# A change to a kernel

A Trainium2 kernel in raw Bass. Each change is traced through the code before it is run; then its result is given, and at the end why.

## The inputs

From the reference program:

~~~python
kernel_name = 'mk_prb_d1_jaxref_r4_eb16c9'
_drawn_inputs = setup_inputs
def setup_inputs(seed: int=0):
    np.random.seed(seed)
    _w = jnp.asarray
    def _L0_attn_setup():
        import jax, jax.numpy as jnp
        import numpy as np
        D_MODEL = 256
        STATE_DIM = 64
        BATCH = 4
        SEQ_LEN = 1024
        key = jax.random.key(seed)
        k_u, k_B, k_C = jax.random.split(key, 3)
        u = jax.random.normal(k_u, (BATCH, SEQ_LEN, D_MODEL), dtype=jnp.float32)
        log_lambda = jnp.linspace(2.94, 4.6, STATE_DIM, dtype=jnp.float32)
        B_w = jax.random.normal(k_B, (STATE_DIM, D_MODEL), dtype=jnp.float32) / np.sqrt(D_MODEL)
        C_w = jax.random.normal(k_C, (D_MODEL, STATE_DIM), dtype=jnp.float32) / np.sqrt(STATE_DIM)
        D = jnp.ones((D_MODEL,), dtype=jnp.float32)
        return {'u': u, 'log_lambda': log_lambda, 'B_w': B_w, 'C_w': C_w, 'D': D}
    _L0_attn_in = _L0_attn_setup()
    def _L0_ffn_setup():
        import jax, jax.numpy as jnp
        import numpy as np
        B, S, D, E, F = (4, 512, 256, 8, 1024)
        MIN_CAPACITY = 4
        def _make_waff():
            g = D // E
            scale = E / D
            w = np.zeros((E, D), np.float32)
            for i in range(E):
                w[i, i * g:(i + 1) * g] = scale
            return jnp.asarray(w)
        key = jax.random.key(seed)
        ks = jax.random.split(key, 6)
        inputs = jax.random.normal(ks[0], (B, S, D), dtype=jnp.float32)
        W1 = jax.random.normal(ks[1], (E, D, F), dtype=jnp.float32) * (1.0 / np.sqrt(D))
        b1 = jnp.zeros((E, F), dtype=jnp.float32)
        W2 = jax.random.normal(ks[2], (E, F, D), dtype=jnp.float32) * (1.0 / np.sqrt(F))
        b2 = jnp.zeros((E, D), dtype=jnp.float32)
        return {'inputs': inputs, 'waff': _make_waff(), 'W1': W1, 'b1': b1, 'W2': W2, 'b2': b2, 'affinity_threshold': jnp.float32(0.5)}
    _L0_ffn_in = _L0_ffn_setup()
    _d = {'L0_attn_u': _L0_attn_in['u'], 'L0_attn_log_lambda': _L0_attn_in['log_lambda'], 'L0_attn_B_w': _L0_attn_in['B_w'], 'L0_attn_C_w': _L0_attn_in['C_w'], 'L0_attn_D': _L0_attn_in['D'], 'L0_ffn_waff': _L0_ffn_in['waff'], 'L0_ffn_W1': _L0_ffn_in['W1'], 'L0_ffn_b1': _L0_ffn_in['b1'], 'L0_ffn_W2': _L0_ffn_in['W2'], 'L0_ffn_b2': _L0_ffn_in['b2'], 'L0_ffn_affinity_threshold': _L0_ffn_in['affinity_threshold']}
    _x0 = _d['L0_attn_u']
    _d['L0_attn_u'] = jax.random.normal(jax.random.fold_in(jax.random.key(seed), 1), (16, 512, 256), dtype=_x0.dtype)
    del _x0
    return _d
def setup_inputs(seed=0):
    import zlib
    import numpy as np
    out = dict(_drawn_inputs(seed))
    spreads = {'L0_attn_D': (1.0, 0.2), 'L0_ffn_b1': (0.0, 0.302), 'L0_ffn_b2': (0.0, 0.1)}
    factors = {}
    for name, (base, spread) in spreads.items():
        noise = np.random.default_rng([zlib.crc32(name.encode()), seed]).standard_normal(out[name].shape)
        drawn = base * np.exp(spread * noise) if base else spread * noise
        out[name] = jnp.asarray(drawn.astype(out[name].dtype))
    for name, factor in factors.items():
        out[name] = (out[name] * factor).astype(out[name].dtype)
    return out
~~~

## The kernel

This version passes the check below. Parts that the changes do not touch are left out, as marked.

~~~python
import concourse.bass as bass
from concourse import mybir
from contextlib import ExitStack
F32 = mybir.dt.float32
F16 = mybir.dt.float16
I32 = mybir.dt.int32
ACT = mybir.ActivationFunctionType
ALU = mybir.AluOpType
AX = mybir.AxisListType
RMAX = bass.bass_isa.ReduceOp.max
P = 128
def moe_ssm_kernel(nc, u, log_lambda, B_w, C_w, D_w, waff, W1, b1, W2, b2, threshold, out, xn_dram, base_dram, num_dram):
    B, S, D = u.shape
    N = B_w.shape[0]
    E, _, F = W1.shape
    Q = S // P
    T = B * Q
    TOKENS = B * S
    K = D // P
    C = F // P
    W = 2 * P
    NT = TOKENS // W + E - 1
    NS = 2 * NT
    PAIRS = B // 2
    UW = K * F
    assert N == 64 and B * E == P and K * F == C * D
# ... lines 27 to 30 left out
    xn_q = xn_dram.rearrange("(b q p) d -> b p q d", p=P, q=Q)
    base_q = base_dram.rearrange("(b q p) d -> b p q d", p=P, q=Q)
# ... lines 33 to 36 left out
    with ExitStack() as ctx:
# ... lines 38 to 43 left out
        whi = sb("whi", 2 * E * UW, F16)
        wlo = sb("wlo", 2 * E * UW, F16)
        ring = sb("ring", 4 * UW)
        work = sb("work", 10 * Q * D)
        ident = sb("ident", P)
        ones = sb("ones", P)
        iota_f = sb("iota_f", P)
# ... lines 51 to 57 left out
        b1t = sb("b1t", E * C)
        lam = sb("lam", 4)
        small = sb("small", 64)
        lam_c = lam[:, 3:4]
        newt = sb("newt", 2 * Q)
        stats = sb("stats", 2 * Q * 6)
        exp_w = sb("exp_w", 2 * E, I32)
        exp_h = sb("exp_h", E, I32)
        tmp_i = sb("tmp_i", 2 * E, I32)
        wnorm = sb("wnorm", E)
        thr_bc = sb("thr_bc", 1)
        mv_s = sb("mv_s", 2 * 4 * Q)
        rstd_s = sb("rstd_s", 2 * 2 * Q)
        ve_s = sb("ve_s", 2 * 2 * Q)
        ratio_all = sb("ratio_all", T)
# ... lines 73 to 78 left out
        idx_x = sb("idx_x", 8, I32)
        idx_b = sb("idx_b", 8, I32)
        bits = sb("bits", 8, I32)
        search = sb("search", 8)
        cnt = sb("cnt", 8)
        mv = [part_(mv_s, n * 4 * Q, 4 * Q) for n in range(2)]
        rstd = [part_(rstd_s, n * 2 * Q, 2 * Q) for n in range(2)]
        ve = [part_(ve_s, n * 2 * Q, 2 * Q) for n in range(2)]
        def part(t, off, n):
            return t[:, off:off + n]
        QD = Q * D
        xb = [part(work, n * QD, QD).rearrange("p (q d) -> p q d", q=Q) for n in range(4)]
        xnb = [part(work, (4 + n) * QD, QD).rearrange("p (q d) -> p q d", q=Q) for n in range(2)]
        xnt = [part(work, (6 + n) * QD, QD).rearrange("p (k s) -> p k s", k=K) for n in range(2)]
        hs = [part(work, 8 * QD + n * S, S) for n in range(2)]
        dxn = part(work, 9 * QD, QD).rearrange("p (q d) -> p q d", q=Q)
        iota_i = part(work, 9 * QD + 3 * D, P).bitcast(I32)
        num_rows = part(work, 6 * QD, S)
        idx_all = part(work, 9 * QD + P, NS).bitcast(I32)
        mask_slot = part(work, 9 * QD + P + NS, NS)
        tile_expert = part(work, 9 * QD + P + 2 * NS, NT).bitcast(I32)
# ... lines 100 to 105 stand in the diff
        st_w = hs[1][0:E, 0:D]
        st_b1 = dxn.rearrange("p q d -> p (q d)")[0:E * C, D:D + P]
        st_b2 = hs[1][0:E, D:2 * D]
        watsq = dxn.rearrange("p q d -> p (q d)")[:, 2 * D:2 * D + K * E]
        TE = T * E
# ... lines 111 to 127 stand in the diff
        h32 = part(ring, E * D, HW)
        hpar = [part(ring, E * D + HW, HW), part(work, 12 * D, HW)]
        hhi = [x[:, 0:HW // 2].bitcast(F16) for x in hpar]
        hlo = [x[:, HW // 2:HW].bitcast(F16) for x in hpar]
        bg, og, yr = [[part(work, (2 * m + n) * 2 * D, 2 * D) for n in range(2)] for m in range(3)]
        o = E * D + 2 * HW
        xg = [part(ring, o + n * 2 * D, 2 * D) for n in range(2)]
        xhi, xlo = [[part(ring, o + 4 * D + (2 * m + n) * D, D).bitcast(F16).rearrange("p (k t) -> p k t", k=K)
# ... lines 136 to 152 left out
        CQ = C // 4
        QW = CQ * W
        ps_x = [ps_s, ps_g]
        ps_o = [ps_bu, ps_num]
        s = {n: sem(n) for n in (
# ... lines 158 to 160 left out
            "dx_ok", "base_ok", "xn_out0", "xn_out1", "base_out0", "base_out1", "base_out2", "base_out3",
            "wsum_ok", "wmax_ok", "wscale_ok", "whi_ok", "wlo_ok",
            "dve_chain", "r_pool", "b1_max", "b1_bound", "xnorm_ok", "xroot_ok", "gelu_ok", "gb_ok",
            "g_pe", "g_out", "aff_used", "aff_ok", "aff_t", "oh_ok", "tri_ok", "counts_ok", "z_ok", "exp_ok", "search",
            "key_hi_ok", "hi_found", "key_lo_ok", "lo_found", "e_ok", "tile_no_ok", "planes_ok", "inverse_ok", "idx_ok",
# ... lines 166 to 172 stand in the diff
        xn_out = [s[f"xn_out{n}"] for n in range(2)]
        base_out = [s[f"base_out{n}"] for n in range(4)]
        def wait(eng, sm, v):
            if not (isinstance(v, int) and v <= 0):
# ... lines 177 to 181 left out
        def _(sp):
# ... lines 183 to 198 left out
            def rows_out(bat, n):
# ... lines 200 to 202 left out
                sp.dma_start(xn_q[bass.ds(b, 1)].rearrange("a p q d -> (a p) q d"), xnb[n % 2]).then_inc(xn_out[n % 2], 16)
            def base_rows_out(bat, n):
# ... lines 205 to 207 left out
                sp.dma_start(base_q[bass.ds(b, 1)].rearrange("a p q d -> (a p) q d"), xb[n]).then_inc(base_out[n], 16)
            def rows_in(bat, n, left):
# ... lines 210 to 212 left out
                sp.dma_start(xb[n], u_q[bass.ds(b, 1)].rearrange("a p q d -> (a p) q d")).then_inc(x_in[n], 16)
            def num_out(bat, h):
# ... lines 215 to 217 left out
                sp.dma_start(num_q[bass.ds(b, 1)].rearrange("a e s -> (a e) s"), hs[h][N:NE, :]).then_inc(s[f"num_out{h}"], 16)
            def weights_in(e, w, cut_before):
# ... lines 220 to 222 left out
                src = (w1_v if w == 0 else w2_v)[bass.ds(e_, 1)].rearrange("a p k f -> (a p) k f")
                sp.dma_start(raw[n].rearrange("p (k f) -> p k f", k=K if w == 0 else C), src).then_inc(w_in[n], 16)
            def turn(i, last=False):
                for pr in range(2):
# ... lines 227 to 233 left out
                    if last and pr == 1:
# ... lines 235 to 237 left out
                        sp.dma_start(num_rows, num_dram).then_inc(s["num_back"], 16)
# ... lines 239 to 244 left out
            with sp.Fori(1, PAIRS // 2 - 1) as i:
                turn(i)
            turn(PAIRS // 2 - 1, last=True)
        @block.gpsimd
        def _(pool):
            g = nc.gpsimd
            link_n = [0]
            def link(ins):
                link_n[0] += 1
                ins.then_inc(s["r_pool"], 1)
                pool.wait_ge(s["r_pool"], link_n[0])
            link(g.memset(ident[:], 1.0))
            link(g.affine_select(out=ident[:], in_=ident[:], compare_op=ALU.is_equal, fill=0.0, base=0,
                                 pattern=[[-1, P]], channel_multiplier=1))
            link(g.memset(ones[:], 1.0))
            link(g.iota(iota_i[:], [[1, P]], base=0, channel_multiplier=0))
            link(g.tensor_copy(iota_f[:], iota_i[:]))
            link(g.iota(iota_i[:, 0:1], [[0, 1]], base=1, channel_multiplier=1))
            g.tensor_copy(pcol[:, 0:1], iota_i[:, 0:1]).then_inc(s["consts"], 1)
            pool.wait_ge(s["consts"], 1)
            def gate(before):
                wait(pool, s["gates"], before)
                g.tensor_tensor(cnt[:, 5:6], ones[:, 0:1], ones[:, 0:1], ALU.add).then_inc(s["gates"], 1)
# ... lines 268 to 271 left out
            def turn(i, last=False):
                for pr in range(2):
                    for h in range(2):
# ... lines 275 to 278 left out
                        g.tensor_tensor(dxn, xnb[h], d_bc[:].rearrange("p (a d) -> p a d", a=1).to_broadcast([P, Q, D]),
# ... lines 280 to 288 left out
            g.partition_all_reduce(small[:, 56:64], small[:, 48:56], P, RMAX).then_inc(s["b1_bound"], 1)
# ... lines 290 to 292 left out
            with pool.Fori(1, PAIRS // 2 - 1) as i:
                turn(i)
            turn(PAIRS // 2 - 1, last=True)
            gx, gb, sc = [s["gx0"], s["gx1"]], [s["gb0"], s["gb1"]], [s["sc0"], s["sc1"]]
            for n in range(2):
                pool.wait_ge(xn_out[n], 16 * (B // 2))
            for n in range(4):
                pool.wait_ge(base_out[n], 16 * (B // 4))
# ... lines 301 to 318 stand in the diff
            def step(m, r, gate_no):
                t_out, t_base = m - 5, m - 3
                if is_tile(m):
                    wait(pool, s["f_xt"], m - 1)
                    gate(gate_no)
                    g.tensor_copy(idx_x[:, 2 * r:2 * r + 2], idx_all[:, bass.ds(m * 2, 2)]).then_inc(s["ix"], 1)
# ... lines 325 to 327 left out
                    for h in range(2):
                        g.indirect_dma_start(out=xg[r % 2][:, h * D:(h + 1) * D], out_offset=None, in_=xn_dram,
                                             in_offset=bass.IndirectOffsetOnAxis(
# ... lines 331 to 337 left out
                if isinstance(m, int) and m == 3:
                    pool.wait_ge(s["mtok_ok"], 1)
                    g.tensor_tensor(e16, e16, mtok.rearrange("p (t a) -> p t a", a=1).to_broadcast([P, T, NS]),
                                    ALU.mult).then_inc(s["kept_e_ok"], 1)
                    pool.wait_ge(s["mask_ok"], 1)
                    for p in range(2):
                        g.memset(bg[p], 0.0).then_inc(s["cleared"], 1)
                    pool.wait_ge(s["cleared"], 4)
                if is_tile(t_base):
                    g.tensor_copy(idx_b[:, 2 * rb:2 * rb + 2], idx_all[:, bass.ds(t_base * 2, 2)]).then_inc(s["ib"], 1)
                if is_tile(t_out):
                    ro = (r + 3) % 4
                    for h in range(2):
                        g.indirect_dma_start(out=out_rows,
                                             out_offset=bass.IndirectOffsetOnAxis(
# ... lines 353 to 355 left out
                if is_tile(t_base):
# ... lines 357 to 359 left out
                    for h in range(2):
                        g.indirect_dma_start(out=bg[rb % 2][:, h * D:(h + 1) * D], out_offset=None, in_=base_dram,
                                             in_offset=bass.IndirectOffsetOnAxis(
# ... lines 363 to 365 left out
            gates = B
            for m in range(8):
                gates = step(m, m % 4, gates)
            with pool.Fori(2, NT // 4) as i:
                for r in range(4):
                    step(i * 4 + r, r, i * 16 + (gates - 32 + 4 * r))
            gates += 4 * (NT // 4 * 4 - 8)
            for m in range(NT // 4 * 4, NT + 5):
                gates = step(m, m % 4, gates)
# ... lines 375 to 377 left out
        def _(act):
            a = nc.scalar
            def wload(e, w, slot):
                v = (w1_v if w == 0 else w2_v)[bass.ds(e, 1)].rearrange("a p k f -> (a p) k f")
                dst = raw[slot].rearrange("p (k f) -> p k f", k=K if w == 0 else C)
# ... lines 383 to 390 left out
            a.activation(small[:, 0:E], ps_g[:, 0:E], ACT.Sqrt).then_inc(s["act_const"], 1)
            def deviation(pair, pr):
                act.wait_ge(s["stats"], pair + 1)
                a.activation(rstd[pr], ve[pr], ACT.Sqrt).then_inc(s["std"], 1)
            def high_parts(pair, pr):
                act.wait_ge(s["wscale_ok"], pair + 1)
                for w in range(2):
                    uu = pair * 2 + w
                    a.activation(whi[:, bass.ds(uu * UW, UW)], raw[2 * pr + w], ACT.Copy,
                                 scale=scale_w[:, bass.ds(uu, 1)]).then_inc(s["whi_ok"], 1)
            def weight_sums(pair, pr, loads):
                for w in range(2):
                    n = 2 * pr + w
                    act.wait_ge(w_in[n], loads)
                    a.activation(whi[:, bass.ds((pair * 2 + w) * UW, UW)], raw[n], ACT.Abs,
                                 accum_out=wsum[:, n:n + 1]).then_inc(s["wsum_ok"], 1)
            def turn(i, first=False, last=False):
                for pr in range(2):
# ... lines 409 to 411 left out
                    for h in range(2):
                        for k in range(K):
                            m = (2 * pr + h) * K + k
                            act.wait_ge(s["xt_ok"], i * (4 * K) + (m + 1))
                            if not (first and pr == 0):
                                act.wait_ge(s["bu_ok"], i * 4 + (2 * pr + h - 1))
                            a.copy(xnt[h][:, k, :], ps_t[:, k * S:(k + 1) * S]).then_inc(s["xt_out"], 1)
                    if first and pr == 0:
# ... lines 420 to 425 stand in the diff
                            act.wait_ge(s[f"num_out{h}"], i * 32 + 16 * pr)
                        a.copy(hs[h][N:NE, :], bu_bank[h][N:NE, :]).then_inc(s["num_ok"], 1)
                    if not (last and pr == 1):
                        deviation(pair + 1, 1 - pr)
            deviation(0, 0)
            weight_sums(0, 0, 16)
            turn(0, first=True)
# ... lines 433 to 440 stand in the diff
            bias, total, above, shift = [search[:, n:n + 1] for n in range(4)]
            chain = [0]
            def then(ins):
                chain[0] += 1
# ... lines 445 to 454 left out
            act.wait_ge(s["key_hi_ok"], 1)
            find(key_hi, 14, s["hi_found"])
            act.wait_ge(s["key_lo_ok"], 1)
            find(key_hi, 16, s["lo_found"])
            def split_x(j, p):
# ... lines 460 to 462 left out
                a.activation(xhi[p].rearrange("p k t -> p (k t)"), ps_x[p][:, 0:K * W], ACT.Copy,
                             scale=XS).then_inc(s["f_xhi"], 1)
            def hidden(j):
                e = act.value_load(tile_expert[0:1, bass.ds(j, 1)], min_val=0, max_val=E - 1)
                for qt in range(4):
# ... lines 468 to 470 left out
                    for c in range(qt * CQ, (qt + 1) * CQ):
                        ins = a.activation(h32[:, c * W:(c + 1) * W], ps_h[qt][:, c % CQ * W:(c % CQ + 1) * W], ACT.Gelu,
                                           bias=b1t[:, bass.ds(e * C + c, 1)], scale=inv_in[:, bass.ds(e, 1)])
                    ins.then_inc(s["f_gelu"], 1)
            act.wait_ge(s["idx_ok"], 1)
# ... lines 476 to 486 left out
        def _(pe):
# ... lines 488 to 498 left out
            t.transpose(ps_g[:, 64:64 + E * C], st_b1, ident[0:E * C, 0:E * C]).then_inc(s["pe_const"], 1)
            t.matmul(ps_g[:, 128:128 + D], ones[0:E, :], st_b2, start=True, stop=True).then_inc(s["pe_const"], 1)
            pe.wait_ge(s["dve_const"], 1)
            for k in range(K):
                last = t.matmul(ps_g[:, 0:E], ones[:], watsq[:, k * E:(k + 1) * E], start=(k == 0), stop=(k == K - 1))
            last.then_inc(s["pe_const"], 1)
            def turn(i):
                for pr in range(2):
                    pair = i * 2 + pr
                    for h in range(2):
                        bat = i * 4 + (2 * pr + h)
                        pe.wait_ge(s["xn_ok"], bat + 1)
                        for k in range(K):
                            if not (isinstance(i, int) and i == 0 and pr == 0 and h == 0):
                                pe.wait_ge(s["xt_out"], bat * K + (k + 1 - K))
                            for q in range(Q):
                                last = t.transpose(ps_t[:, k * S + q * P:k * S + (q + 1) * P],
# ... lines 516 to 540 left out
            pe.wait_ge(s["num_back"], 16)
# ... lines 542 to 545 left out
            last.then_inc(s["num_t"], 1)
# ... lines 547 to 560 left out
            t.matmul(ps_t[:, S:S + 1], ones[:], small[:, 16:17], start=True, stop=True).then_inc(s["aff_t"], 1)
# ... lines 562 to 565 left out
            pe.wait_ge(s["tri_ok"], 1)
            t.matmul(ps_s[:, 0:TE], tri16, oh16, start=True, stop=True)
            t.matmul(ps_bu[:, 0:TE], ones16, oh16, start=True, stop=True).then_inc(s["counts_ok"], 1)
            for e in range(1, E):
                masked(e)
            for tt in range(T):
                if tt % (T // 4) == 0:
                    pe.wait_ge(s["planes_ok"], 1 + tt // (T // 4))
                    pe.wait_ge(s["tile_no_ok"], 1 + tt // (T // 4))
                last = t.matmul(ps_s[:, 0:2 * NS], lo16[:, tt, :], v16[:, :, tt, :], start=(tt == 0), stop=(tt == T - 1))
            last.then_inc(s["inverse_ok"], 1)
# ... lines 577 to 613 left out
            def down(j, p):
# ... lines 615 to 618 left out
                for h in range(2):
                    for c in range(C):
# ... lines 621 to 625 left out
                        hh = hhi[p][:, c * W + h * P:c * W + (h + 1) * P]
                        hl = hlo[p][:, c * W + h * P:c * W + (h + 1) * P]
                        t.matmul(dst, hh, wh, start=(c == 0), stop=False)
                        t.matmul(dst, hh, wl, start=False, stop=False)
                        last = t.matmul(dst, hl, wh, start=False, stop=(c == C - 1))
                last.then_inc(s["f_y"], 1)
            pe.wait_ge(s["idx_ok"], 1)
# ... lines 633 to 652 left out
        def _(dve):
            v = nc.vector
            link_n = [0]
            def link(ins):
                link_n[0] += 1
                ins.then_inc(s["dve_chain"], 1)
                dve.wait_ge(s["dve_chain"], link_n[0])
            def power_of_two(dst, src, n, exps):
                link(v.tensor_scalar(exps, src.bitcast(I32), 23, None, ALU.logical_shift_right))
                link(v.tensor_scalar(exps, exps, -1.0, 268.0, ALU.mult, ALU.add))
                link(v.tensor_scalar(exps, exps, 250.0, 4.0, ALU.min, ALU.max))
                link(v.tensor_scalar(dst.bitcast(I32), exps, 23, None, ALU.logical_shift_left))
            def stats_of(pair, nb, first, between=lambda h: None):
                pr = nb // 2
                for h in range(2):
# ... lines 668 to 672 left out
                    for q in range(Q):
                        c = (h * Q + q) * 6
                        last = v.bn_stats(stats[:, c:c + 6], xb[n][:, q, :])
                    if h == 1:
                        last.then_inc(s["r_dve2"], 1)
                    between(h)
                dve.wait_ge(s["r_dve2"], pair * 2 + 1)
                v.memset(cnt[:, 4:5], 0.0)
                for c in range(2 * Q):
                    last = v.bn_aggr(mv[pr][:, 2 * c:2 * c + 2], stats[:, c * 6:(c + 1) * 6])
                last.then_inc(s["r_dve2"], 1)
                dve.wait_ge(s["r_dve2"], pair * 2 + 2)
                v.tensor_scalar(ve[pr], mv[pr].rearrange("p (t m) -> p t m", m=2)[:, :, 1],
                                EPS, None, ALU.add).then_inc(s["stats"], 1)
            def rstd_of(pair, pr, between=lambda n: None):
                r_ = rstd[pr]
                v_ = ve[pr]
                nw = s["newton"]
                dve.wait_ge(s["std"], pair + 1)
                v.reciprocal(r_, r_).then_inc(nw, 1)
                between(0)
                dve.wait_ge(nw, pair * 5 + 1)
                v.tensor_tensor(newt[:, :], r_, r_, ALU.mult).then_inc(nw, 1)
                between(1)
                dve.wait_ge(nw, pair * 5 + 2)
                v.tensor_tensor(newt[:, :], newt[:, :], v_, ALU.mult).then_inc(nw, 1)
                between(2)
                dve.wait_ge(nw, pair * 5 + 3)
                v.tensor_scalar(newt[:, :], newt[:, :], -0.5, 1.5, ALU.mult, ALU.add).then_inc(nw, 1)
                between(3)
                dve.wait_ge(nw, pair * 5 + 4)
                v.tensor_tensor(r_, r_, newt[:, :], ALU.mult).then_inc(nw, 1)
                dve.wait_ge(nw, pair * 5 + 5)
# ... lines 706 to 712 stand in the diff
                def step(n):
                    if n == 0:
                        dve.wait_ge(s["wmax_ok"], pair * 2 + 2)
                        v.tensor_scalar(ex, wmax[:, 2 * pr:2 * pr + 2].bitcast(I32), 23, None,
                                        ALU.logical_shift_right).then_inc(ws, 1)
# ... lines 718 to 723 left out
                    else:
                        v.tensor_scalar(scale_w[:, bass.ds(pair * 2, 2)].bitcast(I32), ex, 23, None,
# ... lines 726 to 730 left out
            def low_part(pair, pr, w):
                uu = pair * 2 + w
                dve.wait_ge(s["whi_ok"], uu + 1)
                v.scalar_tensor_tensor(out=wlo[:, bass.ds(uu * UW, UW)], in0=raw[2 * pr + w],
                                       scalar=scale_w[:, bass.ds(uu, 1)], in1=whi[:, bass.ds(uu * UW, UW)],
                                       op0=ALU.mult, op1=ALU.subtract).then_inc(s["wlo_ok"], 1)
            def add_y(bat, n):
                dve.wait_ge(s["y_ok"], bat + 1)
                dve.wait_ge(s["dx_ok"], bat * 2 + 2)
                xf = xb[n].rearrange("p q d -> p (q d)")
                if n % 2 == 0:
                    v.tensor_tensor(xf, ps_y[:, :], xf, ALU.add).then_inc(s["base_ok"], 1)
                else:
# ... lines 744 to 752 stand in the diff
                        if not (first and pr == 0):
                            dve.wait_ge(s["xt_ok"], (bat - 1) * K)
                            dve.wait_ge(s["dx_ok"], (bat - 2) * 2 + 1)
                            dve.wait_ge(xn_out[h], pair * 16)
                        for q in range(Q):
                            tt = h * Q + q
                            ins = v.tensor_scalar(xnb[h][:, q, :], xb[n][:, q, :], mv[pr][:, 2 * tt:2 * tt + 1],
                                                  rstd[pr][:, tt:tt + 1], ALU.subtract, ALU.mult)
# ... lines 761 to 768 stand in the diff
                                             ALU.mult, ALU.add).then_inc(s["scan_ok"], 1)
# ... lines 770 to 778 stand in the diff
                        low_part(0, 0, 0)
                        low_part(0, 0, 1)
                    for h in range(2):
                        add_y(i * 4 + (2 * pr + h), 2 * pr + h)
# ... lines 783 to 793 left out
            link(v.reciprocal(lam[:, 3:4], lam[:, 2:3]))
            dve.wait_ge(s["act_const"], 2)
            v.tensor_copy(b1t[:, :], ps_g[:, 64:64 + E * C])
            v.tensor_copy(c_bc[:, :], ps_g[:, 128:128 + D])
            link(v.tensor_scalar(small[:, 8:16], small[:, 0:8], 1e-30, None, ALU.max))
            link(v.reciprocal(small[:, 24:32], small[:, 8:16]))
            link(v.tensor_tensor(small[:, 32:40], small[:, 24:32], ps_g[:, 0:E], ALU.mult))
            link(v.tensor_tensor(small[:, 8:16], small[:, 0:8], small[:, 32:40], ALU.add))
            link(v.tensor_scalar(wnorm[:, :], small[:, 8:16], 0.5, None, ALU.mult))
            v.memset(cnt[:, 0:1], 0.0).then_inc(s["dve_const"], 1)
            dve.wait_ge(s["dve_const"], 2)
            v.tensor_reduce(small[:, 48:56], b1t[:, :].rearrange("p (e c) -> p e c", c=C), AX.X, ALU.max,
                            apply_absolute_value=True).then_inc(s["b1_max"], 1)
            rstd_of(0, 0)
            turn(0, first=True)
            with dve.Fori(1, PAIRS // 2 - 1) as i:
                turn(i)
# ... lines 811 to 834 stand in the diff
            z, cap = small[:, 19:20], small[:, 21:22]
            link(v.tensor_scalar(small[:, 18:19], ps_t[:, S:S + 1], 1.0 / (TOKENS * E), None, ALU.mult))
            v.tensor_tensor(z, small[:, 18:19], thr_bc[:, :], ALU.subtract).then_inc(s["z_ok"], 1)
            link(v.tensor_copy(a_rows, ps_t[:, 0:S]))
            link(v.tensor_scalar(eq_rows, a_rows, 0.0, 0.0, ALU.is_ge, ALU.add, accum_out=cnt[:, 2:3]))
            dve.wait_ge(s["exp_ok"], 1)
            link(v.tensor_scalar(small[:, 17:18], small[:, 20:21], 1.0, None, ALU.add))
            link(v.reciprocal(small[:, 18:19], small[:, 17:18]))
            link(v.tensor_scalar(cap, small[:, 18:19], float(S), None, ALU.mult))
            link(v.tensor_copy(tmp_i[:, 0:1], cap))
            link(v.tensor_copy(small[:, 17:18], tmp_i[:, 0:1]))
            link(v.tensor_tensor(small[:, 18:19], small[:, 17:18], cap, ALU.is_gt))
            link(v.tensor_tensor(cap, small[:, 17:18], small[:, 18:19], ALU.subtract))
            link(v.tensor_scalar(cap, cap, 4.0, float(S), ALU.max, ALU.min))
            sign, kth, kneg = small[:, 22:23], small[:, 23:24], small[:, 17:18]
            link(v.tensor_tensor(kneg, cnt[:, 2:3], cap, ALU.is_lt))
            link(v.tensor_scalar(sign, kneg, -2.0, 1.0, ALU.mult, ALU.add))
            link(v.tensor_scalar(small[:, 18:19], cap, -2.0, float(S + 1), ALU.mult, ALU.add))
            link(v.scalar_tensor_tensor(out=kth, in0=small[:, 18:19], scalar=kneg, in1=cap, op0=ALU.mult, op1=ALU.add))
            v.tensor_scalar(search[:, 3:4], kth, -2.0, float(S + 1), ALU.mult, ALU.add)
            v.memset(search[:, 0:1], -(2.0 ** 13 - 0.5))
# ... lines 856 to 864 stand in the diff
            link(v.tensor_scalar(tmp_i[:, 0:E], ew[:, :, 0], -1.0, 254.0 - 11.0, ALU.mult, ALU.add))
            link(v.tensor_scalar(tmp_i[:, 0:E], tmp_i[:, 0:E], 1.0, None, ALU.max))
            link(v.tensor_scalar(inv_in[:, :].bitcast(I32), tmp_i[:, 0:E], 23, None, ALU.logical_shift_left))
            link(v.scalar_tensor_tensor(out=small[:, 48:56], in0=inv_in[:, :], scalar=float(D) * 2.0 ** 15 * XS,
                                        in1=small[:, 56:64], op0=ALU.mult, op1=ALU.add))
            power_of_two(h_scale[:, :], small[:, 48:56], E, exp_h[:, :])
            link(v.scalar_tensor_tensor(out=tmp_i[:, 0:E], in0=ew[:, :, 1], scalar=-1.0, in1=exp_h[:, :],
                                        op0=ALU.mult, op1=ALU.subtract))
            link(v.tensor_scalar(tmp_i[:, 0:E], tmp_i[:, 0:E], 381.0, None, ALU.add))
            link(v.tensor_scalar(tmp_i[:, 0:E], tmp_i[:, 0:E], 1.0, 254.0, ALU.max, ALU.min))
            link(v.tensor_scalar(inv_out[:, :].bitcast(I32), tmp_i[:, 0:E], 23, None, ALU.logical_shift_left))
            dve.wait_ge(s["gelu_ok"], 1)
            gv = gelu_b.rearrange("p (e c) -> p e c", c=C)
            hb = h_scale[:, :].rearrange("p (e a) -> p e a", a=1).to_broadcast([P, E, C])
            link(v.tensor_tensor(gv, gv, hb, ALU.mult))
            link(v.tensor_copy(gb16[:, 0:E * C], gelu_b))
            v.tensor_tensor(gb16[:, E * C:2 * E * C], gelu_b, gb16[:, 0:E * C], ALU.subtract).then_inc(s["gb_ok"], 1)
# ... lines 882 to 885 left out
            link(v.tensor_reduce(rowmax, te(aff), AX.X, ALU.max))
            link(v.tensor_tensor(te(den), te(aff), bt_(rowmax), ALU.subtract))
            link(v.tensor_scalar(small[:, 40:48], iota_f[:, 0:E], -1.0, float(E), ALU.mult, ALU.add))
            link(v.scalar_tensor_tensor(out=te(rden), in0=te(den), scalar=NEAR, in1=be_(small[:, 40:48]),
                                        op0=ALU.is_ge, op1=ALU.mult))
            link(v.tensor_reduce(best, te(rden), AX.X, ALU.max))
# ... lines 892 to 912 stand in the diff
            link(v.tensor_tensor(pos4, pos4, oh16, ALU.mult))
            link(v.tensor_reduce(pos, te(pos4), AX.X, ALU.add))
            link(v.tensor_copy(pos_i, pos))
            v.tensor_scalar(hi_i, pos_i, 7, None, ALU.logical_shift_right)
            link(v.tensor_scalar(lo_i, pos_i, P - 1, None, ALU.bitwise_and))
            v.tensor_copy(hi_f, hi_i)
            link(v.tensor_copy(lo_f, lo_i))
            def half_tile(half):
                ts = slice(half * T // 2, (half + 1) * T // 2)
                v.tensor_tensor(e16[:, ts, :], iota_f[:, 0:NS].rearrange("p (a j) -> p a j", a=1).to_broadcast([P, T // 2, NS]),
                                hi_f[:, ts].rearrange("p (t a) -> p t a", a=1).to_broadcast([P, T // 2, NS]),
                                ALU.is_equal).then_inc(s["e_ok"], 1)
            def place(quarter):
                ts = slice(quarter * T // 4, (quarter + 1) * T // 4)
# ... lines 927 to 938 stand in the diff
            for quarter in range(4):
                place(quarter)
            tc = tcmp.rearrange("p (j e) -> p j e", e=E)
            link(v.tensor_tensor(tc, iota_f[:, 0:NT].rearrange("p (j a) -> p j a", a=1).to_broadcast([P, NT, E]),
                                 t_incl.rearrange("p (a e) -> p a e", a=1).to_broadcast([P, NT, E]), ALU.is_ge))
            te_f = mask_slot[:, 0:NT]
            link(v.tensor_reduce(te_f, tc, AX.X, ALU.add))
            link(v.tensor_scalar(te_f, te_f, float(E - 1), None, ALU.min))
            link(v.tensor_copy(tile_expert, te_f))
            dve.wait_ge(s["inverse_ok"], 1)
            iv = mask_slot
            link(v.tensor_scalar(iv, ps_s[:, 0:NS], 0.5, float(4 * TOKENS), ALU.is_lt, ALU.mult))
            link(v.tensor_tensor(iv, ps_s[:, 0:NS], iv, ALU.add))
            link(v.scalar_tensor_tensor(out=iv, in0=ps_s[:, NS:2 * NS], scalar=float(P), in1=iv, op0=ALU.mult, op1=ALU.add))
            link(v.tensor_scalar(iv, iv, -1.0, None, ALU.add))
            v.tensor_copy(idx_all, iv).then_inc(s["idx_ok"], 1)
# ... lines 955 to 959 left out
            def kept():
                dve.wait_ge(s["lo_found"], 1)
                thr = small[:, 26:27]
# ... lines 963 to 969 left out
                link(v.tensor_scalar(gt, a_rows, thr, 0.0, ALU.is_gt, ALU.add, accum_out=cnt[:, 3:4]))
                link(v.tensor_tensor(small[:, 27:28], cap, cnt[:, 3:4], ALU.subtract))
                link(v.tensor_scalar(eq_rows, a_rows, thr, None, ALU.is_equal))
                link(v.tensor_tensor_scan(a_rows, ones[:, 0:1].to_broadcast([P, S]), eq_rows, 0.0, ALU.mult, ALU.add))
                link(v.scalar_tensor_tensor(out=eq_rows, in0=a_rows, scalar=small[:, 27:28], in1=eq_rows,
                                            op0=ALU.is_le, op1=ALU.mult))
                v.tensor_tensor(eq_rows, eq_rows, gt, ALU.add).then_inc(s["kept_ok"], 1)
            def kept_half_tiles():
                dve.wait_ge(s["kept_t"], 1)
                link(v.tensor_tensor(aff, ps_num[:, 0:S], oh16, ALU.mult))
                v.tensor_reduce(mtok, te(aff), AX.X, ALU.add).then_inc(s["mtok_ok"], 1)
# ... lines 981 to 988 left out
            def x_low(j, p):
                dve.wait_ge(s["f_xhi"], j + 1)
                v.scalar_tensor_tensor(out=xlo[p].rearrange("p k t -> p (k t)"), in0=ps_x[p][:, 0:K * W], scalar=XS,
                                       in1=xhi[p].rearrange("p k t -> p (k t)"), op0=ALU.mult,
                                       op1=ALU.subtract).then_inc(s["f_xlo"], 1)
            def h_parts(j, p):
                e = dve.value_load(tile_expert[0:1, bass.ds(j, 1)], min_val=0, max_val=E - 1)
                for qt in range(4):
# ... lines 997 to 1000 left out
                    v.tensor_scalar(hhi[p][:, cs], h32[:, cs], h_scale[:, bass.ds(e, 1)], None,
                                    ALU.mult).then_inc(s["f_hhi"], 1)
                    dve.wait_ge(s["f_hhi"], j * 4 + (1 + qt))
                    v.scalar_tensor_tensor(out=hlo[p][:, cs], in0=h32[:, cs], scalar=h_scale[:, bass.ds(e, 1)],
                                           in1=hhi[p][:, cs], op0=ALU.mult, op1=ALU.subtract).then_inc(s["f_hlo"], 1)
            def result(j, p, k):
                e = dve.value_load(tile_expert[0:1, bass.ds(j, 1)], min_val=0, max_val=E - 1)
                dve.wait_ge(s["f_y"], j + 1)
                halves = [slice(h * D, (h + 1) * D) for h in range(2)]
                for hs_ in halves:
                    last = v.scalar_tensor_tensor(out=yr[p][:, hs_], in0=ps_o[p][:, hs_], scalar=inv_out[:, bass.ds(e, 1)],
                                                  in1=g_bc[:, bass.ds(e * D, D)], op0=ALU.mult, op1=ALU.subtract)
# ... lines 1013 to 1015 left out
                for h, hs_ in enumerate(halves):
                    last = v.scalar_tensor_tensor(out=yr[p][:, hs_], in0=yr[p][:, hs_],
                                                  scalar=mask_slot[:, bass.ds(j * 2 + h, 1)], in1=bg[p][:, hs_],
# ... lines 1019 to 1049 left out
def kernel(**inputs):
# ... lines 1051 to 1065 left out
    base = nc.dram_tensor("base_rows", rows, F32).ap()
# ... lines 1067 to 1070 left out
~~~

## The check

Each version is built for the chip and then run in the instruction-level simulator with its race detector on. The run must end, and the outputs must be finite and agree with the reference within bounds. A version can fail by a data race, a semaphore race, a deadlock, NaN or inf, wrong values, a read of memory that it has not written, or a refusal by the build. The simulator fills memory that was never written with NaN and refuses most reads of bytes that still belong to an earlier tile.

## Change 1, to the kernel above

~~~diff
--- before.py
+++ after.py
@@ -100,6 +100,7 @@
         gb16 = part(work, 9 * QD + P + 2 * NS + NT, E * C).bitcast(F16)
         ones16 = part(work, 9 * QD + 2 * D, P // 2).bitcast(F16)
         tri16 = part(work, 9 * QD + 2 * D + P // 2, P // 2).bitcast(F16)
+        neg16 = part(work, 9 * QD + 2 * D + P, P // 2).bitcast(F16)
         raw = [part(ring, n * UW, UW) for n in range(4)]
         st_b = dxn.rearrange("p q d -> p (q d)")[0:N, 0:D]
         st_c = hs[0][:, 0:K * 2 * N].rearrange("p (k r n) -> p k r n", k=K, r=2)
@@ -111,17 +112,18 @@
         aff, a_rows, eq_rows = [part(work, n * TE, TE) for n in range(3)]
         oh16 = part(work, 3 * TE, TE // 2).bitcast(F16)
         o = 3 * TE + TE // 2
-        (xnorm, sq0, sq1, ratio, best, rowmax, pos, hi_f, lo_f, tnum, mtok) = [part(work, o + n * T, T) for n in range(11)]
-        pos_i, hi_i, lo_i = [part(work, o + (11 + n) * T, T).bitcast(I32) for n in range(3)]
+        (best, rowmax, pos, hi_f, lo_f, tnum, mtok) = [part(work, o + n * T, T) for n in range(7)]
+        pos_i, hi_i, lo_i = [part(work, o + (7 + n) * T, T).bitcast(I32) for n in range(3)]
         o += 14 * T
         lo16 = part(work, o, T * P // 2).bitcast(F16).rearrange("p (t l) -> p t l", l=P)
         e16 = part(work, o + T * P // 2, T * NS // 2).bitcast(F16).rearrange("p (t j) -> p t j", j=NS)
         diff, cnt_e, scan_e, pos4 = [part(work, o + n * TE, TE) for n in range(4)]
-        den, rden = [part(work, 7 * QD + n * TE, TE) for n in range(2)]
+        den, rden = [part(ring, n * TE, TE) for n in range(2)]
+        xnorm, sq0, sq1, ratio = [part(ring, 2 * TE + n * T, T) for n in range(4)]
         v16 = part(ring, 4 * UW - T * NS, T * NS).bitcast(F16).rearrange("p (r t j) -> p r t j", r=2, j=NS)
         g_bc = part(ring, 0, E * D)
         tcmp = part(ring, E * D, NT * E)
-        gelu_b = part(work, 6 * QD + S, E * C)
+        gelu_b = part(ring, 2 * TE + 4 * T, E * C)
         key_hi = part(ring, E * D + NT * E, S)
         signs = part(ring, E * D + NT * E + S, S // 2).bitcast(F16)
         HW = C * W
@@ -166,7 +168,7 @@
             "kept_ok", "kept_t", "mtok_ok", "kept_e_ok", "kept_inv", "mask_ok",
             "gx0", "gx1", "gb0", "gb1", "sc0", "sc1", "ix", "ib",
             "f_xt", "f_xhi", "f_xlo", "f_h", "f_gelu", "f_hhi", "f_hlo", "f_y", "f_yr", "f_ym", "f_o",
-            "gates", "num_out0", "num_out1", "num_back", "num_t", "cleared", "r_dve2", "newton", "wchain", "ratio_c")}
+            "gates", "num_out0", "num_out1", "num_back", "num_t", "cleared", "r_dve2", "newton", "wchain", "ratio_c", "ratios_ok")}
         block = ctx.enter_context(nc.Block())
         x_in = [s[f"x_in{n}"] for n in range(4)]
         w_in = [s[f"w_in{n}"] for n in range(4)]
@@ -301,18 +303,20 @@
             link(g.tensor_copy(ones16, ones[:]))
             link(g.iota(iota_i[:, 0:T], [[1, Q], [Q, B]], base=0, channel_multiplier=0))
             link(g.tensor_copy(tnum, iota_i[:, 0:T]))
-            g.affine_select(out=tri16, in_=ones16, compare_op=ALU.is_gt, fill=0.0, base=0,
-                            pattern=[[1, P]], channel_multiplier=-1).then_inc(s["tri_ok"], 1)
+            link(g.tensor_scalar(neg16, ones[:], -1.0, None, ALU.mult))
+            g.affine_select(out=tri16, in_=neg16, compare_op=ALU.is_ge, fill=0.0, base=0,
+                            pattern=[[-1, P]], channel_multiplier=1).then_inc(s["tri_ok"], 1)
             for quarter in range(4):
                 pool.wait_ge(s["e_ok"], 1 + quarter // 2)
                 ts = slice(quarter * T // 4, (quarter + 1) * T // 4)
                 g.tensor_tensor(v16[:, 1, ts, :], e16[:, ts, :],
                                 tnum[:, ts].rearrange("p (t a) -> p t a", a=1).to_broadcast([P, T // 4, NS]),
                                 ALU.mult).then_inc(s["tile_no_ok"], 1)
-            pool.wait_ge(s["idx_ok"], 1)
+            pool.wait_ge(s["inverse_ok"], 1)
             for p in range(2):
                 g.memset(xg[p], 0.0).then_inc(s["cleared"], 1)
             pool.wait_ge(s["cleared"], 2)
+            pool.wait_ge(s["idx_ok"], 1)
             bound = pool.to_reg(TOKENS - 1)
             def is_tile(j):
                 return not isinstance(j, int) or 0 <= j < NT
@@ -420,6 +424,9 @@
                         high_parts(pair, pr)
                     if not (last and pr == 1):
                         weight_sums(pair + 1, 1 - pr, i * 16 + 16 * (1 + pr))
+                    if last and pr == 1:
+                        act.wait_ge(s["xnorm_ok"], 1)
+                        a.activation(sq0, xnorm, ACT.Sqrt).then_inc(s["xroot_ok"], 1)
                     for h in range(2):
                         act.wait_ge(s["bu_ok"], i * 4 + (2 * pr + h + 1))
                         if not (first and pr == 0):
@@ -433,8 +440,6 @@
             with act.Fori(1, PAIRS // 2 - 1) as i:
                 turn(i)
             turn(PAIRS // 2 - 1, last=True)
-            act.wait_ge(s["xnorm_ok"], 1)
-            a.activation(sq0, xnorm, ACT.Sqrt).then_inc(s["xroot_ok"], 1)
             a.activation(gelu_b, b1t[:, :], ACT.Gelu).then_inc(s["gelu_ok"], 1)
             act.wait_ge(s["z_ok"], 1)
             a.activation(small[:, 20:21], small[:, 19:20], ACT.Exp, scale=-1.0).then_inc(s["exp_ok"], 1)
@@ -706,7 +711,8 @@
                 v.tensor_tensor(newt[:, :], mv[pr].rearrange("p (t m) -> p t m", m=2)[:, :, 1], r_,
                                 ALU.mult).then_inc(s["ratio_c"], 1)
                 dve.wait_ge(s["ratio_c"], pair + 1)
-                v.tensor_tensor(ratio_all[:, bass.ds(pair * (2 * Q), 2 * Q)], newt[:, :], r_, ALU.mult)
+                v.tensor_tensor(ratio_all[:, bass.ds(pair * (2 * Q), 2 * Q)], newt[:, :], r_,
+                                ALU.mult).then_inc(s["ratios_ok"], 1)
             def weight_scales(pair, pr, steps=False):
                 ws = s["wchain"]
                 ex = exp_w[:, bass.ds(pair * 2, 2)]
@@ -744,9 +750,31 @@
                     v.tensor_tensor(xf[:, 0:2 * D], ps_s[:, 0:2 * D], xf[:, 0:2 * D], ALU.add)
                     v.tensor_tensor(xf[:, 2 * D:4 * D], ps_g[:, 0:2 * D], xf[:, 2 * D:4 * D],
                                     ALU.add).then_inc(s["base_ok"], 1)
+            def te(x):
+                return x.rearrange("p (t e) -> p t e", e=E)
+            def bt_(x):
+                return x.rearrange("p (t a) -> p t a", a=1).to_broadcast([P, T, E])
+            def be_(x):
+                return x.rearrange("p (a e) -> p a e", a=1).to_broadcast([P, T, E])
+            def square_norms():
+                dve.wait_ge(s["ratios_ok"], PAIRS)
+                v.tensor_copy(xnorm.rearrange("p (q b) -> p q b", q=Q),
+                              ratio_all[:, :].rearrange("p (b q) -> p q b", q=Q)).then_inc(s["xnorm_ok"], 1)
+            def norms():
+                dve.wait_ge(s["xroot_ok"], 1)
+                link(v.tensor_scalar(sq1, sq0, 1e-30, None, ALU.max))
+                link(v.reciprocal(ratio, sq1))
+                link(v.tensor_tensor(sq1, ratio, xnorm, ALU.mult))
+                link(v.tensor_tensor(ratio, sq1, sq0, ALU.add))
+                link(v.tensor_scalar(xnorm, ratio, 0.5 * float(D) ** 0.5, None, ALU.mult))
+            def denominators():
+                link(v.tensor_tensor(te(den), bt_(xnorm), be_(wnorm[:, :]), ALU.mult))
+                link(v.tensor_scalar(den, den, 1e-9, None, ALU.add))
             def turn(i, first=False, last=False):
                 for pr in range(2):
                     pair = i * 2 + pr
+                    if last and pr == 1:
+                        square_norms()
                     for h in range(2):
                         n = 2 * pr + h
                         bat = i * 4 + n
@@ -761,8 +789,7 @@
                         ins.then_inc(s["xn_ok"], 1)
                     if not (first and pr == 0):
                         low_part(pair, pr, 0)
-                        if not (last and pr == 1):
-                            low_part(pair, pr, 1)
+                        low_part(pair, pr, 1)
                     def states(h):
                         dve.wait_ge(s["bu_ok"], i * 4 + (2 * pr + h + 1))
                         v.tensor_tensor_scan(hs[h][0:N, :], lam_c[0:N, :].to_broadcast([N, S]), bu_bank[h][0:N, :], 0.0,
@@ -770,9 +797,11 @@
                     if first and pr == 0:
                         weight_scales(0, 0)
                     if last and pr == 1:
+                        norms()
                         states(0)
+                        denominators()
                         states(1)
-                        low_part(pair, pr, 1)
+                        link(v.reciprocal(rden, den))
                     else:
                         stats_of(pair + 1, 2 * (1 - pr), i * 16 + 16 * (1 + pr), states)
                     if first and pr == 0:
@@ -811,24 +840,7 @@
             turn(PAIRS // 2 - 1, last=True)
             for n in range(2):
                 dve.wait_ge(base_out[n], 16 * (B // 4))
-            def te(x):
-                return x.rearrange("p (t e) -> p t e", e=E)
-            def bt_(x):
-                return x.rearrange("p (t a) -> p t a", a=1).to_broadcast([P, T, E])
-            def be_(x):
-                return x.rearrange("p (a e) -> p a e", a=1).to_broadcast([P, T, E])
-            v.tensor_copy(xnorm.rearrange("p (q b) -> p q b", q=Q),
-                          ratio_all[:, :].rearrange("p (b q) -> p q b", q=Q)).then_inc(s["xnorm_ok"], 1)
-            dve.wait_ge(s["xroot_ok"], 1)
-            link(v.tensor_scalar(sq1, sq0, 1e-30, None, ALU.max))
-            link(v.reciprocal(ratio, sq1))
-            link(v.tensor_tensor(sq1, ratio, xnorm, ALU.mult))
-            link(v.tensor_tensor(ratio, sq1, sq0, ALU.add))
-            link(v.tensor_scalar(xnorm, ratio, 0.5 * float(D) ** 0.5, None, ALU.mult))
-            link(v.tensor_tensor(te(den), bt_(xnorm), be_(wnorm[:, :]), ALU.mult))
-            link(v.tensor_scalar(den, den, 1e-9, None, ALU.add))
             dve.wait_ge(s["num_t"], 1)
-            link(v.reciprocal(rden, den))
             link(v.tensor_tensor(aff, ps_num[:, 0:TE], rden, ALU.mult))
             v.tensor_reduce(small[:, 16:17], aff, AX.X, ALU.add).then_inc(s["aff_ok"], 1)
             dve.wait_ge(s["aff_t"], 1)
@@ -856,9 +868,10 @@
             link(v.tensor_scalar(eq_rows, a_rows, sign, 0.0, ALU.mult, ALU.add))
             key_i = rden.bitcast(I32)
             link(v.tensor_scalar(key_i, eq_rows.bitcast(I32), 16, None, ALU.arith_shift_right))
-            link(v.tensor_copy(key_hi, key_i))
+            v.tensor_copy(key_hi, key_i).then_inc(s["key_hi_ok"], 1)
+            dve.wait_ge(s["key_hi_ok"], 1)
             link(v.tensor_scalar(key_i, eq_rows.bitcast(I32), 0xFFFF, None, ALU.bitwise_and))
-            v.tensor_copy(eq_rows, key_i).then_inc(s["key_hi_ok"], 1)
+            v.tensor_copy(eq_rows, key_i)
             low_half = eq_rows
             dve.wait_ge(s["b1_bound"], 1)
             ew = exp_w[:, :].rearrange("p (e w) -> p e w", w=2)
@@ -892,21 +905,20 @@
             v.tensor_tensor(te(oh16), be_(small[:, 40:48]), bt_(best), ALU.is_equal).then_inc(s["oh_ok"], 1)
             dve.wait_ge(s["counts_ok"], 1)
             link(v.tensor_copy(cnt_e.rearrange("p (e t) -> p t e", e=E), te(ps_bu[:, 0:TE])))
-            ce = cnt_e.rearrange("p (e t) -> p e t", e=E)
             link(v.tensor_tensor_scan(scan_e, ones[:, 0:1].to_broadcast([P, TE]), cnt_e, 0.0, ALU.mult, ALU.add))
-            link(v.tensor_tensor(scan_e, scan_e, cnt_e, ALU.subtract))
-            n_e, tiles_e, t_incl, adj = small[:, 0:8], small[:, 8:16], small[:, 24:32], small[:, 32:40]
-            link(v.tensor_reduce(n_e, ce, AX.X, ALU.add))
-            link(v.tensor_scalar(sq0, iota_f[:, 0:T], float(W), None, ALU.mult))
-            link(v.tensor_tensor(diff.rearrange("p (e t) -> p e t", e=E),
-                                 n_e.rearrange("p (e a) -> p e a", a=1).to_broadcast([P, E, T]),
-                                 sq0.rearrange("p (a t) -> p a t", a=1).to_broadcast([P, E, T]), ALU.is_gt))
-            link(v.tensor_reduce(tiles_e, diff.rearrange("p (e t) -> p e t", e=E), AX.X, ALU.add))
+            n_e, end_e, t_incl, adj = small[:, 0:8], small[:, 8:16], small[:, 24:32], small[:, 32:40]
+            tiles_e = small[:, 40:48]
+            link(v.tensor_copy(end_e, scan_e.rearrange("p (e t) -> p e t", e=E)[:, :, T - 1]))
+            v.tensor_copy(n_e[:, 0:1], end_e[:, 0:1])
+            link(v.tensor_tensor(n_e[:, 1:E], end_e[:, 1:E], end_e[:, 0:E - 1], ALU.subtract))
+            link(v.tensor_scalar(tiles_e, n_e, float(W - 1), None, ALU.add))
+            link(v.tensor_copy(tmp_i[:, 0:E], tiles_e))
+            link(v.tensor_scalar(tmp_i[:, 0:E], tmp_i[:, 0:E], W.bit_length() - 1, None, ALU.logical_shift_right))
+            link(v.tensor_copy(tiles_e, tmp_i[:, 0:E]))
             link(v.tensor_tensor_scan(t_incl, ones[:, 0:E], tiles_e, 0.0, ALU.mult, ALU.add))
             link(v.tensor_tensor(adj, t_incl, tiles_e, ALU.subtract))
-            link(v.tensor_tensor_scan(tiles_e, ones[:, 0:E], n_e, 0.0, ALU.mult, ALU.add))
-            link(v.tensor_tensor(tiles_e, tiles_e, n_e, ALU.subtract))
-            link(v.scalar_tensor_tensor(out=adj, in0=adj, scalar=float(W), in1=tiles_e, op0=ALU.mult, op1=ALU.subtract))
+            link(v.tensor_tensor(end_e, end_e, n_e, ALU.subtract))
+            link(v.scalar_tensor_tensor(out=adj, in0=adj, scalar=float(W), in1=end_e, op0=ALU.mult, op1=ALU.subtract))
             link(v.tensor_tensor(scan_e.rearrange("p (e t) -> p e t", e=E), scan_e.rearrange("p (e t) -> p e t", e=E),
                                  adj.rearrange("p (e a) -> p e a", a=1).to_broadcast([P, E, T]), ALU.add))
             link(v.tensor_tensor(te(pos4), te(ps_s[:, 0:TE]), scan_e.rearrange("p (e t) -> p t e", e=E), ALU.add))
@@ -927,12 +939,12 @@
                 v.tensor_tensor(lo16[:, ts, :], iota_f[:, :].rearrange("p (a l) -> p a l", a=1).to_broadcast([P, T // 4, P]),
                                 lo_f[:, ts].rearrange("p (t a) -> p t a", a=1).to_broadcast([P, T // 4, P]),
                                 ALU.is_equal).then_inc(s["planes_ok"], 1)
-            half_tile(0)
             dve.wait_ge(s["hi_found"], 1)
             v.tensor_scalar(search[:, 4:5], search[:, 0:1], -1.0, None, ALU.mult)
             link(v.tensor_scalar(key_hi, key_hi, search[:, 0:1], 2.0 ** 17, ALU.add, ALU.mult))
             v.memset(search[:, 0:1], -(2.0 ** 15 - 0.5))
             v.tensor_tensor(key_hi, key_hi, low_half, ALU.add).then_inc(s["key_lo_ok"], 1)
+            half_tile(0)
             half_tile(1)
             dve.wait_ge(s["e_ok"], 2)
             link(v.tensor_scalar(v16[:, 0], e16, pcol[:, 0:1], None, ALU.mult))
~~~

### Trace

1. Hunks in order.
- New `neg16` view in `work`.
- `xnorm, sq0, sq1, ratio, den, rden, gelu_b` move from `work` to `ring`. `best` to `mtok`, and `pos_i` to `lo_i`, shift down in `work`.
- New semaphore `ratios_ok`.
- Pool: `tri16` is built from -1 with `is_ge`. The `xg` memsets wait on `inverse_ok`, and `idx_ok` is waited on afterwards.
- ACT: the root of `xnorm` moves into the last half turn, and `gelu_b` follows the turns.
- DVE: `ratio_all` writes increment `ratios_ok`. `square_norms`, `norms` and `denominators` run in the last half turn. `low_part(..., 1)` is issued earlier there.
- DVE: `key_hi_ok` fires earlier. Expert counts come from ends of the scan, through `tmp_i` and `small[:, 40:48]`. `half_tile(0)` comes after the `hi_found` work.

2. Sizes. B=16, S=512, D=256, so Q=4, T=64, E=8, TE=512, K=2, C=8, W=256, UW=2048, NT=39, NS=78, PAIRS=8, QD=1024. `neg16` is at 9QD+640..704. `tri16` ends at 640 and `iota_i` starts at 768. `idx_all`, `mask_slot`, `tile_expert` and `gb16` fill 128..387. No overlap with a live neighbour; the `dxn` bytes below it are written by Pool's own earlier turns, and `ones16` already lies in that same area.

3. Ring views. `den` 0..512, `rden` 512..1024, four vectors 1024..1280, `gelu_b` 1280..1344. All lie in `raw[0]` (0..2048). Is `raw[0]` still live when `square_norms` writes 1024..1088? Its last expert is pair 6 (pr=0); pair 7 uses `raw[2]` and `raw[3]`, 4096..8192. The ACT read is `high_parts(6,0)`, and DVE's `low_part(6,0,0)` waits `whi_ok` 13, so that read has completed. The DVE read precedes `rstd_of(7,1)`, whose last write carries `ratios_ok`. `dve.wait_ge(s["ratios_ok"], PAIRS)` therefore sits behind both. SP's calls to `weights_in` are in lines left out; no ninth expert exists to load.

4. Is the value 8 reachable? `rstd_of(0, 0)` gives 1. The call for the next pair stands in left-out lines 783 to 793, but pair 7's normalisation reads `rstd[1]` right after `square_norms`, so that call must be issued before. One engine makes all eight increments, so only one reading of 8 exists.

5. Wait cycle in the last half turn? DVE: `square_norms` (`xnorm_ok`), normalise (`xn_ok`), `low_part` 0 and 1 (`whi_ok` 15, 16), then `norms` (`xroot_ok`). ACT: `high_parts(7,1)`, needing `wscale_ok` 8 from the half turn before; the `xnt` copies, which need PE (`xt_ok`, and `bu_ok` 13 and 14) and `xn_ok`; then `act.wait_ge(s["xnorm_ok"], 1)` and the root; only then `bu_ok` 15 and 16. Every wait points to an instruction issued earlier on the other queue. `states(0)` waits on PE alone. The order closes without a cycle.

6. Chain counts. `link` keeps a Python counter, so it would break inside a Fori. `norms`, `denominators` and the new reciprocal are called only under `last and pr == 1`, in `turn(PAIRS // 2 - 1, last=True)`, traced once. `te`, `bt_` and `be_` are now defined ahead of `turn`. Each dependent step in `norms` is linked, which meets the Trainium skill's warning under "VectorE: DVE Perf Modes" that DRAIN does not protect a same-engine read-after-write.

7. `gelu_b` on ACT follows the `xnorm_ok` wait, which sits behind every reader of `raw[0]`. Its reader is behind `gelu_ok`.

8. Does `g_bc` (ring 0..2048) now clobber live `den`, `rden` or `gelu_b`? `rden` is used until `best`. The writes of `g_bc` are in lines left out, so neither their engine nor their place is visible. PE's `masked(e)` for e from 1 follows `counts_ok`, which follows `oh_ok`, after `best`; anything done for expert 0 earlier is unseen. No printed line shows a conflict; this is the main residue.

9. Small vectors in `work`. `best` at 1792, `rowmax` 1856, `pos` 1920 and `hi_f` 1984 are in `xb[1]`, covered by DVE's waits on `base_out[0..1]`. `lo_f` at 2048 is in `xb[2]`, written after `counts_ok`; PE's matmul there waits `tri_ok`, which Pool gives only after waiting all four `base_out`. `tnum` at 2112 is written by Pool after its own waits. `pos_i` to `lo_i` end at 2432, below `lo16` at 2688.

10. Triangle. The test value is p - i; `is_ge` keeps -1 where i <= p. So `ps_s` at output row i is minus the count over p >= i. The old value was the count over p < i. The subtraction of `cnt_e` from the scan is removed, so inclusive scan minus suffix equals exclusive scan plus count below i. For cnt 5 with 2 below row i: old 0+2, new 5-3=2. Equal, and exact in fp16 and fp32. `neg16` is linked before `affine_select` reads it. Is `tri16` read elsewhere? Only the `ps_s` matmul is printed.

11. Expert counts. `end_e` takes column T-1 of each expert, the running total. `n_e[0]=end[0]`, the rest are differences. The unlinked copy of column 0 is followed by a linked instruction on the same FIFO engine before `n_e` is read. Tiles: (n+255) >> 8, as 256.bit_length()-1 = 8. n=0 gives 0, 1 gives 1, 256 gives 1, 257 gives 2, matching the old count of thresholds below n. Values are integers under 2^24, and the shift reads int32 `tmp_i`.

12. `adj` = tile start*256 - (end - n), as before. `small[:, 40:48]` was read by the `oh16` comparison, complete before `counts_ok`. The ends in `scan_e` are read before the adjustment is added in place. `t_incl` stays until `tcmp`.

13. Key planes. `key_hi` is copied, DVE waits its own `key_hi_ok`, then rewrites `key_i`, so write-after-read is ordered. ACT's find reads `key_hi` and `search`, whose writes are issued earlier on DVE. `eq_rows` has no increment of its own, but many linked DVE instructions come before `low_half` is read. One increment serves both waits at 1.

14. `half_tile(0)` after `hi_found`. Does find need PE or Pool, both of which might wait on `e_ok`? The find body is left out. The earlier order already waited `hi_found` before `half_tile(1)` and all `planes_ok`, so only Pool's first two quarters shift, and nothing printed in ACT's search depends on `tile_no_ok`.

15. `xg` is ring 6144..7168, inside `v16` (3200..8192). PE is its reader, and `inverse_ok` rides on the last matmul, which itself waited for all of `planes_ok` and `tile_no_ok`. Thus both writers and the reader are finished before the memset. DVE's later reads are of `ps_s`, not `v16`. Pool still waits `idx_ok` before reading `idx_all`.

16. Weighing. No certain fault was found. The riskiest new access is the write of `xnorm` and `den` over `raw[0]`, closed by `dve.wait_ge(s["ratios_ok"], PAIRS)` behind `low_part(6,0,0)` and its `whi_ok` wait. The unseen writers of `g_bc` leave some chance of a race or wrong values. The forecast is a pass.

Verdict before the run: it passes the check (chance of passing: 82 in 100).

### Result

The version passed the check.

## Why change 1 passed

A near version failed with a data race:

~~~text
RaceCondition: Single-core race (core 0)
READ(ratio_all) without proper synchronization with prior op WRITE(ratio_all) which is DVE instruction #352, but this READ is only synchronized with DVE instructions through #351.
Prior Instruction I-5496 : DVE TensorTensor wait:S[ratio_c]>=8 out=[dt.float32@ratio_all_set+56:[[64, 128], [1, 8]]] in=[dt.float32@newt_set:[[8, 128], [1, 8]], dt.float32@rstd_s_set+8:[[16, 128], [1, 8]]] op=AluOpType.mult 
Current Instruction I-5497 : DVE TensorCopy out=[dt.float32@ring_set+1024:[[8192, 128], [1, 64]]] in=[dt.float32@ratio_all_set:[[64, 128], [1, 4], [4, 16]]]  update:S[xnorm_ok]++1
~~~

From that version to this one:

~~~diff
--- before.py
+++ after.py
@@ -169,5 +169,5 @@
             "gx0", "gx1", "gb0", "gb1", "sc0", "sc1", "ix", "ib",
             "f_xt", "f_xhi", "f_xlo", "f_h", "f_gelu", "f_hhi", "f_hlo", "f_y", "f_yr", "f_ym", "f_o",
-            "gates", "num_out0", "num_out1", "num_back", "num_t", "cleared", "r_dve2", "newton", "wchain", "ratio_c")}
+            "gates", "num_out0", "num_out1", "num_back", "num_t", "cleared", "r_dve2", "newton", "wchain", "ratio_c", "ratios_ok")}
         block = ctx.enter_context(nc.Block())
         x_in = [s[f"x_in{n}"] for n in range(4)]
@@ -712,5 +712,6 @@
                                 ALU.mult).then_inc(s["ratio_c"], 1)
                 dve.wait_ge(s["ratio_c"], pair + 1)
-                v.tensor_tensor(ratio_all[:, bass.ds(pair * (2 * Q), 2 * Q)], newt[:, :], r_, ALU.mult)
+                v.tensor_tensor(ratio_all[:, bass.ds(pair * (2 * Q), 2 * Q)], newt[:, :], r_,
+                                ALU.mult).then_inc(s["ratios_ok"], 1)
             def weight_scales(pair, pr, steps=False):
                 ws = s["wchain"]
@@ -757,4 +758,5 @@
                 return x.rearrange("p (a e) -> p a e", a=1).to_broadcast([P, T, E])
             def square_norms():
+                dve.wait_ge(s["ratios_ok"], PAIRS)
                 v.tensor_copy(xnorm.rearrange("p (q b) -> p q b", q=Q),
                               ratio_all[:, :].rearrange("p (b q) -> p q b", q=Q)).then_inc(s["xnorm_ok"], 1)
~~~

The easiest place to break is `square_norms`. It now runs in the last half turn, directly behind the last write of `ratio_all`, on the same engine. `dve.wait_ge(s["ratios_ok"], PAIRS)` keeps it right: eight pairs each add one to `ratios_ok`, so 8 means that the last slice has been written.

The near version lacks the semaphore, the increment and this wait. Its message names the pair: I-5496 writes `ratio_all_set+56` (pair 7, 7*8 = 56, eight columns), and I-5497 copies all 64 columns into `ring_set+1024`, which is `xnorm`. The wait on `ratio_c` at 8 covers only the instruction before the write, hence "only synchronized with DVE instructions through #351".

The rule, from the message, is that issue order on the DVE does not make a same-engine read-after-write safe; a wait or an explicit drain must cover the writer. "VectorE: DVE Perf Modes" says the same of the chip, where stale reads were measured. The near version on a chip is not run, and the simulator pass settles nothing there.

In the passing kernel the write also had no increment, but the copy came after the whole last turn. Likely protection: waits such as `bu_ok`, which depend through PE on a later DVE increment of `xn_ok`.

The trace in hindsight. The forecast was right, but the deciding hazard was closed only in part. Step 4 counted the eight increments correctly and step 3 placed `ratios_ok` on the last write. Neither asked whether the copy could read `ratio_all` before that write landed. Step 6 applied the read-after-write warning to `norms` alone, and step 16 credited the wait with guarding `raw[0]`. 

Steps 3, 4, 8 and 14 rested partly on left-out lines: the weight loads, the `rstd_of` call, the writers of `g_bc` and the body of `find`. For the simulated run the pass settles the `g_bc` doubt of step 8 and the search doubt of step 14.

To carry over. When a DVE read is moved up to stand directly behind the DVE write of the same buffer, check that a wait or an explicit drain covers that write itself, not just the instruction before it, and that a wait's count reaches the last write.
